# A change to a kernel

A Trainium2 kernel in raw Bass. Each change is traced through the code before it is run; then its result is given, and at the end why.

## The inputs

The reference program's inputs, by name, type and shape:

~~~text
L0_attn_x: float32 [8, 512, 256]
L0_attn_ln_w: float32 [256]
L0_attn_ln_b: float32 [256]
L0_attn_Wq: float32 [256, 256]
L0_attn_Wk: float32 [256, 256]
L0_attn_Wv: float32 [256, 512]
L0_attn_Wg: float32 [256, 512]
L0_attn_g_norm_w: float32 [128]
L0_attn_Wo: float32 [512, 256]
L0_ffn_wqkv: float32 [2, 256, 1536]
L0_ffn_q_scale: float32 [2, 64]
L0_ffn_k_scale: float32 [2, 64]
L0_ffn_wo: float32 [2, 512, 256]
L0_ffn_ln_g: float32 [2, 256]
L0_ffn_ln_b: float32 [2, 256]
L0_ffn_w1: float32 [2, 256, 1364]
L0_ffn_b1: float32 [2, 1364]
L0_ffn_w2: float32 [2, 682, 256]
L0_ffn_b2: float32 [2, 256]
L1_attn_W_DQ: float32 [256, 64]
L1_attn_W_UQ: float32 [64, 256]
L1_attn_W_QR: float32 [64, 128]
L1_attn_W_DKV: float32 [256, 64]
L1_attn_W_UK: float32 [64, 256]
L1_attn_W_UV: float32 [64, 256]
L1_attn_W_KR: float32 [256, 8]
L1_attn_W_O: float32 [256, 256]
L1_ffn_gate_w: float32 [256, 8]
L1_ffn_w1: float32 [8, 256, 1024]
L1_ffn_w2: float32 [8, 1024, 256]
~~~

## The kernel

This version passes the check below. Parts that the changes do not touch are left out, as marked.

~~~python
import concourse.bass as bass
from concourse import mybir
from contextlib import ExitStack
import numpy as np
F32 = mybir.dt.float32
BF16 = mybir.dt.bfloat16
I32 = mybir.dt.int32
ALU = mybir.AluOpType
ACT = mybir.ActivationFunctionType
AX = mybir.AxisListType
P = 128
B, T, D = 8, 512, 256
NT = T // P
# ... lines 14 to 93 left out
    at, cols, firsts, before = 0, [], [], []
# ... lines 95 to 120 left out
def block_layer(nc, I, l, x_d, S):
    AJ = {n: i for i, n in enumerate(act_jobs(l))}
    DJ = {n: i for i, n in enumerate(dve_jobs(l))}
# ... lines 124 to 126 left out
    with ctx:
# ... lines 128 to 183 left out
        prob = [qk[:, i, :] for i in range(3)]
        PT = [qk[:, 3, :], rot[:, 0, :]]
# ... lines 186 to 210 left out
            before = sb("before", [P, P])
# ... lines 212 to 226 left out
        rrec = sb("rrec", [P, 2 * NT, 4])
# ... lines 228 to 245 left out
        mmA = bsem("mmA")
        outA = bsem("outA")
        mmD = bsem("mmD")
        outD = bsem("outD")
# ... lines 250 to 256 left out
        rinv_rdy = bsem("rinv_rdy")
        qk_rdy = bsem("qk_rdy")
        mx_rdy = bsem("mx_rdy")
        rrec_rdy = bsem("rrec_rdy")
        p_rdy = bsem("p_rdy")
# ... lines 262 to 290 left out
        def _(sp):
# ... lines 292 to 300 left out
            if l:
                sp.dma_start(S["rows"][E * REG:E * REG + P, :], zrows[:]).then_inc(zero_in, 16)
                sp.dma_start(S["acc"][0:B * T, :].rearrange("(p n) c -> p n c", p=P), zrows[:, 0:D].unsqueeze(1).broadcast_to((P, B * T // P, D))).then_inc(zero_in, 16)
                sp.dma_start(S["acc"][B * T:B * T + P, :], zrows[:, 0:D]).then_inc(zero_in, 16)
            def batch(b, following):
# ... lines 306 to 311 left out
                for t in range(NT):
                    sp.wait_ge(outD, DJ["wo", t] + 1)
# ... lines 314 to 318 left out
                if l == 0:
                    sp.wait_ge(outD, DJ["w2", NT - 1] + 1)
                    sp.dma_start(S["cur"][b], cur[:]).then_inc(stores, 16)
                    sp.wait_ge(outD, DJ["rout", NT - 1] + 1)
                    sp.dma_start(S["s"][b], s_tm[:]).then_inc(stores, 16)
                    sp.wait_ge(stores, 32)
                else:
# ... lines 326 to 328 left out
                    sp.wait_ge(outD, DJ["lo", NT - 1] + 1)
# ... lines 330 to 349 left out
        def _(pe):
            na, nd = [0], [0]
            def slotA(name):
                k = AJ[name]
                assert k == na[0], (name, k, na[0])
                na[0] += 1
                if beforeA[k] > 0:
                    pe.wait_ge(outA, beforeA[k])
                return pA[:, colsA[k]]
            def slotD(name):
                k = DJ[name]
                assert k == nd[0], (name, k, nd[0])
                nd[0] += 1
                if beforeD[k] > 0:
                    pe.wait_ge(outD, beforeD[k])
                return pD[:, colsD[k]]
            def transposes(name, src, chunks):
# ... lines 367 to 369 left out
                last.then_inc(mmA, 1)
# ... lines 371 to 378 left out
            def latent_attention():
# ... lines 380 to 383 left out
                pe.wait_ge(outA, AJ["x1T", NT - 1] + 1)
# ... lines 385 to 396 left out
                pe.wait_ge(outD, DJ["lat",] + 1)
                for t in range(NT):
                    ps = slotA(("lv", t))
                    nc.tensor.matmul(ps[:, 0:D], latT[0:LAT, 1, tile_cols(t)], W["lWv"][:], start=True, stop=True).then_inc(mmA, 1)
# ... lines 401 to 408 left out
                def values(g):
                    pe.wait_ge(masked, 4 * g + 4)
                    pe.wait_ge(outA, AJ["lv", NT - 1] + 1)
# ... lines 412 to 416 left out
                    last.then_inc(mmA, 1)
                def by_token(g):
                    pe.wait_ge(outA, AJ["av", g] + 1)
# ... lines 420 to 449 left out
                pe.wait_ge(outD, DJ["aTM", LG - 1] + 1)
                for t in range(NT):
                    transposes(("attnT", t), lambda c: attn[:, t, c * P:(c + 1) * P], DC)
                for t in range(NT):
                    pe.wait_ge(outA, AJ["attnT", t] + 1)
                    ps = slotD(("lo", t))
                    project(ps[:, 0:D], lambda c: attnT[:, c, tile_cols(t)], lambda c: W["lWo"][:, c, :], DC).then_inc(mmD, 1)
            def v_product(t):
                ps = slotA(("v", t))
                project(ps[:, 0:512], shifted_lhs(t), lambda c: W["wqkv"][:, c, 1024:1536], DC).then_inc(mmA, 1)
            pe.wait_ge(loaded, 16 * len(names) + 16)
            pe.wait_ge(const_v, 1)
            with pe.Fori(0, B):
# ... lines 463 to 467 left out
                for t in range(NT):
                    if t + 1 < NT:
                        stream_transposes(t + 1)
                    pe.wait_ge(outA, AJ["curT" if l else "xT", t] + 1)
# ... lines 472 to 480 left out
                for t in range(NT):
                    if l == 0:
                        zl = lambda c: zT[:, c, tile_cols(t)]
                        pe.wait_ge(outA, AJ["zaT", t] + 1)
# ... lines 485 to 487 left out
                        project(ps[:, 0:RV], zl, lambda c: W["rWv"][:, c, :], DC).then_inc(mmA, 1)
# ... lines 489 to 492 left out
                for u in range(2 * NT + 3):
                    if u < 2 * NT:
                        t, hh = u // 2, u % 2
                        pe.wait_ge(outA, AJ["qkT", t] + 1)
                        ps = slotA(("S", u))
                        lo = 0 if t else 1
# ... lines 499 to 506 left out
                        last.then_inc(mmA, 1)
                    if 2 <= u < 2 * NT + 2:
                        w = u - 2
                        pe.wait_ge(p_rdy, w + 1)
# ... lines 511 to 516 left out
                    if u >= 3:
                        w = u - 3
                        t, hh = w // 2, w % 2
                        pe.wait_ge(outD, DJ["PT", w] + 1)
                        ps = slotD(("O", w))
                        lo = 0 if t else 1
# ... lines 523 to 534 left out
                for t in range(NT):
                    pe.wait_ge(outD, DJ["O", 2 * t + 1] + 1)
                    ps = slotD(("wo", t))
                    project(ps[:, 0:D], lambda c: oT[:, c, tile_cols(t)], lambda c: W["wo"][:, c, :], 4).then_inc(mmD, 1)
                if l == 0:
                    for t in range(NT):
                        pe.wait_ge(outA, AJ["rT", t] + 1)
# ... lines 542 to 555 left out
                        project(ps[:, 0:RV], lambda c: zT[:, c, tile_cols(t)], lambda c: W["rWg"][:, c, :], DC).then_inc(mmA, 1)
                        pe.wait_ge(outD, DJ["AT", t] + 1)
# ... lines 558 to 570 left out
                for c in range(NHC):
                    n = HSZ[c]
                    if c == 0:
                        pe.wait_ge(outA, AJ["zT", NT - 1] + 1)
                    ps = slotA(("g", c))
                    project(ps[0:n, 0:T], lambda k: W["w1"][:, k, HID + c * HCH:HID + c * HCH + n], lambda k: zT[:, k, :], DC).then_inc(mmA, 1)
# ... lines 577 to 581 left out
                for t in range(NT):
                    if t == 0:
                        pe.wait_ge(outD, DJ["a", NHC - 1] + 1)
# ... lines 585 to 587 left out
                if l == 0:
                    for t in range(NT):
                        pe.wait_ge(outA, AJ["roT", t] + 1)
# ... lines 591 to 598 left out
        def _(act):
            na = [0]
            def take(name):
                k = AJ[name]
                assert k == na[0], (name, k, na[0])
                na[0] += 1
                act.wait_ge(mmA, k + 1)
                return pA[:, colsA[k]]
# ... lines 607 to 612 left out
            def by_channel(name, t):
                ps = take(name)
                nc.scalar.copy(curT[:, :, 1 + t * P:1 + (t + 1) * P], ps[:, 0:D].rearrange("p (c n) -> p c n", c=DC)).then_inc(outA, 1)
            def latent_attention():
                for t in range(NT):
                    act.wait_ge(outD, DJ["w2", t] + 1)
# ... lines 619 to 621 left out
                for t in range(NT):
                    ps = take(("lv", t))
                    nc.scalar.copy(Vaug[:, t, :, 0:LDH], ps[:, 0:D].rearrange("p (h d) -> p h d", h=LH)).then_inc(outA, 1)
                def av(g):
                    ps = take(("av", g))
                    nc.scalar.copy(aT[:, g, :], ps[:, 0:T]).then_inc(outA, 1)
                def pad_keys(g, i):
                    r = slice(32 * i, 32 * i + 32)
                    nc.scalar.copy(Kpad[r, g % 2, i, :], KT[r, g, :]).then_inc(kpad, 1)
                act.wait_ge(outD, DJ["kc", 0] + 1)
                for i in range(4):
                    pad_keys(0, i)
                act.wait_ge(outD, DJ["rt",] + 1)
                nc.scalar.activation(rt[:, 1], rt[:, 0], ACT.Exp).then_inc(a_step, 1)
                for g in range(LG):
                    for i in range(4):
                        act.wait_ge(outD, DJ["sc", 4 * g + i] + 1)
                        ph = Pl[:, g % 2, i, :]
                        nc.scalar.activation(ph, ph, ACT.Exp, scale=1.0 / SQ24).then_inc(lexp, 1)
# ... lines 641 to 645 left out
                for t in range(NT):
                    ps = take(("attnT", t))
                    nc.scalar.copy(attnT[:, :, t * P:(t + 1) * P], ps[:, 0:D].rearrange("p (c n) -> p c n", c=DC)).then_inc(outA, 1)
            def v_copy(t):
                ps = take(("v", t))
                nc.scalar.copy(v_tm[:, t, :], ps[:, 0:512]).then_inc(outA, 1)
            def output_squares(t):
                act.wait_ge(outD, DJ["ro", t] + 1)
# ... lines 654 to 658 left out
            with act.Fori(0, B):
                by_channel(("curT" if l else "xT", 0), 0)
                for t in range(NT):
                    if t + 1 < NT:
                        by_channel(("curT" if l else "xT", t + 1), t + 1)
                    act.wait_ge(mmD, DJ["qk", t] + 1)
                    if t >= 2:
                        act.wait_ge(outD, DJ["qk", t - 2] + 1)
                    nc.scalar.activation(sq[:, t % 2, :], pD[:, colsD[DJ["qk", t]]], ACT.Square).then_inc(squares, 1)
# ... lines 668 to 672 left out
                for t in range(NT):
                    if l == 0:
                        ps = take(("rv", t))
                        nc.scalar.copy(rv[:, t, :], ps[:, 0:512]).then_inc(outA, 1)
# ... lines 677 to 679 left out
                    nc.scalar.copy(qkT[:, :, t * P:(t + 1) * P], ps[:].rearrange("p (c n) -> p c n", c=8)).then_inc(outA, 1)
                for u in range(2 * NT):
                    act.wait_ge(mx_rdy, u + 1)
                    if u >= 3:
                        act.wait_ge(mmD, DJ["PT", u - 3] + 1)
                    ps = take(("S", u))
                    lo = 0 if u // 2 else P
                    for i in range(4):
                        last = nc.scalar.activation(prob[u % 3][:, i * 256 + lo:(i + 1) * 256], ps[:, i * 256 + lo:(i + 1) * 256], ACT.Exp,
                                                    bias=mx[:, u, i:i + 1], accum_out=rsum[:, u, i:i + 1])
                    last.then_inc(outA, 1)
                    act.wait_ge(rrec_rdy, u + 1)
                    for i in range(4):
                        pi = prob[u % 3][:, i * 256 + lo:(i + 1) * 256]
                        last = nc.scalar.activation(pi, pi, ACT.Copy, scale=rrec[:, u, i:i + 1])
                    last.then_inc(p_rdy, 1)
                if l == 0:
                    for t in range(NT):
                        ps = take(("rT", t))
                        nc.scalar.copy(rqkT[:, :, t * P:(t + 1) * P], ps[:, 0:512].rearrange("p (c n) -> p c n", c=4)).then_inc(outA, 1)
# ... lines 700 to 706 left out
                for c in range(NHC):
                    n = HSZ[c]
                    if c >= 2:
                        act.wait_ge(outD, DJ["a", c - 2] + 1)
# ... lines 711 to 714 left out
                for t in range(0 if l else NT):
                    ps = take(("roT", t))
                    act.wait_ge(og_rdy, NT)
                    nc.scalar.copy(roT[:, :, t * P:(t + 1) * P], ps[:, 0:512].rearrange("p (c n) -> p c n", c=4)).then_inc(outA, 1)
# ... lines 719 to 724 left out
        def _(pool):
# ... lines 726 to 766 left out
            with pool.Fori(0, B) as b:
                for t in range(NT):
# ... lines 769 to 772 left out
                    nc.gpsimd.tensor_tensor(qk[:, t, :], qk[:, t, :], rot[:, t % 2, :], ALU.add).then_inc(rinv_rdy, 1)
                if l == 0:
                    for t in range(NT):
                        pool.wait_ge(outD, DJ["rqk", t] + 1)
# ... lines 777 to 783 left out
                if l:
                    norm_scale(0)
                    norm_scale(1)
                    for g in range(LG):
                        pool.wait_ge(outD, DJ["lq", g] + 1)
                        nc.gpsimd.tensor_tensor(QT[:, g, :], rm1[:, g % 2, :], rm2[:, g % 2, :], ALU.add).then_inc(lq_rdy, 1)
                    for h in range(LH):
# ... lines 791 to 795 left out
                        nc.gpsimd.tensor_tensor(pair, pair, tri[:].unsqueeze(1).broadcast_to((P, 2, P)), ALU.mult).then_inc(masked, 1)
# ... lines 797 to 812 left out
        def _(dve):
            nd, ns, nln = [0], [0], [0]
            def take(name):
                k = DJ[name]
                assert k == nd[0], (name, k, nd[0])
                nd[0] += 1
                dve.wait_ge(mmD, k + 1)
                return pD[:, colsD[k]]
# ... lines 821 to 826 left out
            def per_head(ap, n):
                return ap.unsqueeze(2).broadcast_to((P, ap.shape[1], n))
# ... lines 829 to 840 left out
            wide = lambda ap: ap.unsqueeze(2).broadcast_to((P, NT, E))
# ... lines 842 to 862 left out
            def router_weights():
                step(nc.vector.tensor_tensor(rt1[:, 6], rt1[:, 3], rt1[:, 4], ALU.add))
                step(nc.vector.reciprocal(rt1[:, 7], rt1[:, 6]))
                step(nc.vector.tensor_tensor(route[:, 2:4, :], rt1[:, 3:5], rt1[:, 7:8].broadcast_to((P, 2, NT)), ALU.mult))
            def router_ranks():
# ... lines 868 to 873 left out
                dve.wait_ge(outD, DJ["rank",] + 1)
            def router_rows():
# ... lines 876 to 880 left out
                nc.vector.tensor_copy(xn[:, :, D + 1:D + 2].bitcast(I32), token[:].unsqueeze(2))
                nc.vector.tensor_copy(xn[:, :, D:D + 1], route[:, 2, :].unsqueeze(2)).then_inc(weight_rdy, 1)
# ... lines 883 to 893 left out
            def latent_attention(batch):
# ... lines 895 to 904 left out
                dve.wait_ge(outD, DJ["kr",] + 1)
# ... lines 906 to 916 left out
                for h in range(LH):
                    g, i = h // 4, h % 4
                    if g >= 2 and i == 0:
                        dve.wait_ge(mmA, AJ["av", g - 2] + 1)
# ... lines 921 to 931 left out
                    elif h in (2, 4):
                        router_pick((h - 2) // 2)
                    elif h == 6:
                        router_weights()
                    elif h == 7:
                        router_ranks()
                    elif h == 9:
# ... lines 939 to 943 left out
                nc.vector.tensor_copy(xn[:, :, D:D + 1], route[:, 3, :].unsqueeze(2)).then_inc(weight_rdy, 1)
                by_token(LG - 1)
                for t in range(NT):
                    ps = take(("lo", t))
                    nc.vector.tensor_copy(s2[:, t, :], ps[:, 0:D]).then_inc(outD, 1)
            def by_token(g):
# ... lines 950 to 953 left out
                nc.vector.tensor_tensor(attn[:, :, 4 * g * LDH:4 * (g + 1) * LDH].rearrange("p t (h d) -> p t h d", h=4), pv[:, :, :, 0:LDH],
                                        rg.unsqueeze(3).broadcast_to((P, NT, 4, LDH)), ALU.mult).then_inc(outD, 1)
# ... lines 956 to 973 left out
            with dve.Fori(0, B) as b:
                for t in range(0 if l else NT):
                    ln_apply(t, [x_tm[:, t, :]], xn)
                def scale_qk(t):
                    dve.wait_ge(rinv_rdy, t + 1)
                    nc.vector.tensor_tensor(heads(qk[:, t, :], 16), heads(qk[:, t, :], 16), per_head(rinv[:, t, :], DH), ALU.mult).then_inc(qk_rdy, 1)
                for t in range(NT):
# ... lines 981 to 984 left out
                    if t >= 2:
                        dve.wait_ge(rinv_rdy, t - 1)
                    dve.wait_ge(squares, t + 1)
                    nc.vector.tensor_tensor(o1, pv, Ct[:, t].unsqueeze(2).broadcast_to((P, 2, 8, DH)), ALU.mult)
                    for s in range(2):
                        to, of = slice(32 * s, 32 * s + 32), slice(32 * (1 - s), 32 * (1 - s) + 32)
                        nc.vector.tensor_tensor(o2[:, :, :, to], pv[:, :, :, of], St[:, t, :, to].unsqueeze(2).broadcast_to((P, 2, 8, 32)), ALU.mult)
                    nc.vector.tensor_reduce(ssq[:, t, :], heads(sq[:, t % 2, :], 16), AX.X, ALU.add).then_inc(outD, 1)
                    dve.wait_ge(outD, DJ["qk", t] + 1)
# ... lines 994 to 1007 left out
                if l == 0:
                    for t in range(NT):
# ... lines 1010 to 1015 left out
                        elif t == 0:
                            dve.wait_ge(rinv_rdy, NT)
                        nc.vector.tensor_tensor(o1, pv, W["rC"][:, t].unsqueeze(2).broadcast_to((P, 8, 2, 32)), ALU.mult)
                        nc.vector.tensor_tensor(o2[:, :, 0, :], pv[:, :, 1, :], W["rS"][:, t, :, 0, :], ALU.mult)
                        nc.vector.tensor_tensor(o2[:, :, 1, :], pv[:, :, 0, :], W["rS"][:, t, :, 1, :], ALU.mult).then_inc(outD, 1)
                for u in range(2 * NT + 3):
                    if u < 2 * NT:
                        dve.wait_ge(mmA, AJ["S", u] + 1)
                        lo = 0 if u // 2 else P
                        nc.vector.tensor_reduce(mx[:, u, :], heads(pA[:, colsA[AJ["S", u]]], 4)[:, :, lo:256], AX.X, ALU.max, negate=True).then_inc(mx_rdy, 1)
                    if 2 <= u < 2 * NT + 2:
                        w = u - 2
                        k = 0 if w // 2 else 1
                        ps = take(("PT", w))
                        if l == 0 and w == 1:
                            dve.wait_ge(rqk_rdy, NT)
                        if w >= 2:
                            dve.wait_ge(mmD, DJ["O", w - 2] + 1)
                        nc.vector.tensor_copy(PT[w % 2].rearrange("p (h k q) -> p h k q", h=4, k=2)[:, :, k:2, :],
                                              ps.rearrange("p (h k q) -> p h k q", h=4, k=2)[:, :, k:2, :]).then_inc(outD, 1)
                    if u < 2 * NT:
                        dve.wait_ge(outA, AJ["S", u] + 1)
                        nc.vector.reciprocal(rrec[:, u, :], rsum[:, u, :]).then_inc(rrec_rdy, 1)
                    if u >= 3:
                        w = u - 3
                        t, hh = w // 2, w % 2
                        ps = take(("O", w))
# ... lines 1043 to 1062 left out
                if l == 0:
# ... lines 1064 to 1067 left out
                    def gate(t):
                        dve.wait_ge(rrs_rdy, t + 1)
                        dve.wait_ge(outA, AJ["rg", t] + 1)
# ... lines 1071 to 1073 left out
                    for t in range(NT):
                        ps = take(("AT", t))
                        nc.vector.tensor_tensor(AT[:, t % 2, :].rearrange("p (b a n) -> p b a n", b=2, a=2),
                                                ps[:].rearrange("p (b n) -> p b n", b=2)[:, :, 0:2 * P].rearrange("p b (a n) -> p b a n", a=2),
                                                tri[:].unsqueeze(1).unsqueeze(1).broadcast_to((P, 2, 2, P)), ALU.mult).then_inc(outD, 1)
# ... lines 1079 to 1099 left out
                for c in range(NHC):
                    n = HSZ[c]
                    ps = take(("a", c))
                    dve.wait_ge(outA, AJ["g", c] + 1)
# ... lines 1104 to 1138 left out
def latent_ring_a():
    j = []
    for b, here, ahead, behind in latent_stages():
# ... lines 1142 to 1164 left out
                j += [("attnT", b - 1, 0), ("attnT", b - 1, 1)]
            if c == 3 and ahead:
                j += [("qkT", b + 1, 2)]
            if c == 4 and ahead:
                j += [("qkT", b + 1, 3)]
# ... lines 1170 to 1177 stand in the diff
                j += [("lv", b, 0), ("lv", b, 1)]
            if u == 9 and here:
                j += [("av", b, 0)]
    return j
def latent_ring_d():
# ... lines 1183 to 1185 left out
    for b, here, ahead, behind in latent_stages():
# ... lines 1187 to 1191 left out
        for c in range(NHC):
            if here:
                j += [("a", b, c)]
            if c == 2 and behind:
                j += [("aTM", b - 1, 3), ("rank", b - 1)]
# ... lines 1197 to 1202 stand in the diff
                j += [("w2", b, 0), ("w2", b, 1)]
            if behind and u in (2, 3):
                j += [("lo", b - 1, u - 2)]
            if here and u == 4:
                j += [("lat", b), ("kr", b), ("rt", b)]
# ... lines 1208 to 1216 left out
WIDE = ("qkT", "S", "qk", "PT", "kr", "lq", "sc")
# ... lines 1218 to 1231 left out
def latent_layer(nc, I, x_d, S):
    l = 1
    ring_a, ring_d = latent_ring_a(), latent_ring_d()
    AJ = {n: i for i, n in enumerate(ring_a)}
    DJ = {n: i for i, n in enumerate(ring_d)}
    colsA, waitA, doneA = shared_ring(ring_a, ())
    colsD, waitD, doneD = shared_ring(ring_d, ())
    ctx = ExitStack()
    with ctx:
# ... lines 1241 to 1281 left out
        prob = [qk[:, i, :] for i in range(3)]
        PT = [PT_even[:], rot[:, 0, :]]
# ... lines 1284 to 1301 left out
        rrec = sb("rrec", [P, 2 * NT, 4])
# ... lines 1303 to 1307 left out
        before = sb("before", [P, P])
# ... lines 1309 to 1328 left out
        mmA = sem("mmA")
        mmD = sem("mmD")
        outA = sem("outA")
        outD = sem("outD")
# ... lines 1333 to 1336 left out
        rinv_rdy = sem("rinv_rdy")
        qk_rdy = sem("qk_rdy")
        mx_rdy = sem("mx_rdy")
        rrec_rdy = sem("rrec_rdy")
        p_rdy = sem("p_rdy")
# ... lines 1342 to 1361 left out
        def _(sp):
# ... lines 1363 to 1370 left out
            for b, here, ahead, behind in latent_stages():
                if here:
                    for t in range(NT):
                        sp.wait_ge(outD, doneD["wo", b, t // 2])
# ... lines 1375 to 1379 left out
                if here:
                    if behind:
                        sp.wait_ge(mmA, AJ["attnT", b - 1, 1] + 1)
# ... lines 1383 to 1389 left out
                if behind:
                    sp.wait_ge(outD, doneD["lo", b - 1, 1])
# ... lines 1392 to 1402 left out
        def _(pe):
            na, nd = [0], [0]
            def slotA(*name):
                k = AJ[name]
                assert k == na[0], (name, k, ring_a[na[0]])
                na[0] += 1
                if waitA[k][0] > 0:
                    pe.wait_ge(outA, waitA[k][0])
                return pA[:, colsA[k]]
            def slotD(*name):
                k = DJ[name]
                assert k == nd[0], (name, k, ring_d[nd[0]])
                nd[0] += 1
                if waitD[k][0] > 0:
                    pe.wait_ge(outD, waitD[k][0])
                return pD[:, colsD[k]]
# ... lines 1419 to 1424 left out
            def pair_transposes(name, b, i, src):
                ps = slotA(name, b, i)
# ... lines 1427 to 1429 left out
                last.then_inc(mmA, 1)
# ... lines 1431 to 1436 left out
            def qk_product(b, t):
                pe.wait_ge(outA, doneA["curT", b, t // 2])
                ps = slotA("qk", b, t)
                project(ps[:, 0:512], shifted_lhs(t), lambda c: W["wqkv"][:, c, 0:512], DC)
                project(ps[:, 512:1024], shifted_lhs(t), lambda c: W["wqkv"][:, c, 512:1024], DC).then_inc(mmA, 1)
            def v_product(b, t):
                ps = slotA("v", b, t)
                project(ps[:, 0:512], shifted_lhs(t), lambda c: W["wqkv"][:, c, 1024:1536], DC).then_inc(mmA, 1)
            def head_transposes(b, t):
                pe.wait_ge(qk_rdy, NT * b + t + 1)
                ps = slotA("qkT", b, t)
                for c in range(8):
                    last = nc.tensor.transpose(ps[:, c * P:(c + 1) * P], qk[:, t, c * P:(c + 1) * P], ident[:])
                last.then_inc(mmA, 1)
            def local_scores(b, u):
                t, hh = u // 2, u % 2
                pe.wait_ge(outA, doneA["qkT", b, t])
                ps = slotA("S", b, u)
                lo = 0 if t else 1
                for bank in range(2):
                    nc.tensor.matmul(ps[:, bank * 512:(bank + 1) * 512].rearrange("p (h k q) -> p h k q", h=2, k=2)[:, :, lo:2, :],
                                     identb[:], maskw[:, lo:2, :].unsqueeze(1).broadcast_to((P, 2, 2 - lo, P)), start=True, stop=False)
                for i in range(4):
                    h = 4 * hh + i
                    r = slice(64 * (h % 2), 64 * (h % 2) + 64)
                    last = nc.tensor.matmul(ps[:, place(i) * 256 + lo * P:(place(i) + 1) * 256], qkT[r, h // 2, tile_cols(t)],
                                            qkT[r, 4 + h // 2, (t - 1 + lo) * P:(t + 1) * P], start=False, stop=(i >= 2))
# ... lines 1464 to 1478 stand in the diff
                    for k in range(lo, 2):
                        for i in (2 * pr, 2 * pr + 1):
                            h = 4 * hh + i
                            last = nc.tensor.matmul(ps[64 * (i % 2):64 * (i % 2) + 64, pr * P:(pr + 1) * P],
                                                    v_tm[:, t - 1 + k, h * DH:(h + 1) * DH],
                                                    PT[w % 2][:, (2 * place(i) + k) * P:(2 * place(i) + k + 1) * P],
                                                    start=(k == lo), stop=(k == 1))
                last.then_inc(mmD, 1)
            def out_projection(b):
                for i in range(2):
                    pe.wait_ge(outD, doneD["O", b, 4 * i + 3])
                    ps = slotD("wo", b, i)
# ... lines 1491 to 1493 left out
            def up_projection(b, c):
                n = HSZ[c]
                if c == 0:
                    pe.wait_ge(outA, doneA["zT", b, 1])
                ps = slotA("g", b, c)
                project(ps[0:n, 0:T], lambda k: W["w1"][:, k, HID + c * HCH:HID + c * HCH + n], lambda k: zT[:, k, :], DC).then_inc(mmA, 1)
                ps = slotD("a", b, c)
                project(ps[0:n, 0:T], lambda k: W["w1"][:, k, c * HCH:c * HCH + n], lambda k: zT[:, k, :], DC).then_inc(mmD, 1)
            def down_projection(b):
                rows = [min(HCH, HSZ[c] + (c == NHC - 1)) for c in range(NHC)]
                pe.wait_ge(outD, doneD["a", b, NHC - 1])
                for i in range(2):
                    ps = slotD("w2", b, i)
# ... lines 1507 to 1509 left out
            def latent_projections(b):
                pe.wait_ge(outA, doneA["x1T", b, 1])
                xT = lambda c: x1T[:, c, :]
                ps = slotD("lat", b)
                project(ps[:, 0:T], lambda c: W["lWd"][:, c, :], xT, DC).then_inc(mmD, 1)
                ps = slotD("kr", b)
# ... lines 1516 to 1518 left out
                ps = slotD("rt", b)
# ... lines 1520 to 1522 left out
            def latent_values_in(b):
                pe.wait_ge(outD, doneD["lat", b])
                for i in range(2):
                    ps = slotA("lv", b, i)
# ... lines 1527 to 1529 left out
                    last.then_inc(mmA, 1)
            def keys_queries(b, g):
                pe.wait_ge(outD, doneD["lat", b])
                ps = slotD("kc", b, g)
                pq = slotD("lq", b, g)
# ... lines 1535 to 1537 left out
            def latent_scores(b, w, rounds):
                g, pr = w // 2, w % 2
                pe.wait_ge(lq_rdy, LG * b + g + 1)
                for r in rounds:
                    ps = slotD("sc", b, w, r)
# ... lines 1543 to 1548 left out
            def latent_values(b, g):
                pe.wait_ge(masked, PAIRS * b + 2 * g + 2)
                pe.wait_ge(outA, doneA["lv", b, 1])
                ps = slotA("av", b, g)
# ... lines 1553 to 1556 left out
                last.then_inc(mmA, 1)
            def by_token(b, g):
                pe.wait_ge(outA, doneA["av", b, g])
                ps = slotD("aTM", b, g)
# ... lines 1561 to 1563 left out
            def latent_output(b, i):
                pe.wait_ge(outA, doneA["attnT", b, 1])
                ps = slotD("lo", b, i)
# ... lines 1567 to 1569 left out
            def ranks(b):
                pe.wait_ge(chosen, b + 1)
                ps = slotD("rank", b)
# ... lines 1573 to 1577 left out
            for b, here, ahead, behind in latent_stages():
# ... lines 1579 to 1611 left out
                for c in range(NHC):
# ... lines 1613 to 1621 left out
                    if c == 3 and behind:
                        pe.wait_ge(outD, doneD["aTM", b - 1, 3])
# ... lines 1624 to 1659 left out
        def _(act):
            na = [0]
            def takeA(*name):
                k = AJ[name]
                assert k == na[0], (name, k, ring_a[na[0]])
                na[0] += 1
                act.wait_ge(mmA, k + 1)
                return pA[:, colsA[k]]
# ... lines 1668 to 1671 left out
            def stream_in(b, i):
                ps = takeA("curT", b, i)
                nc.scalar.copy(curT[:, :, 1 + 2 * i * P:1 + 2 * (i + 1) * P], two_tiles(ps)).then_inc(outA, 1)
            def qk_in(b, t):
                ps = takeA("qk", b, t)
                if t == NT - 1 and b >= 3:
                    act.wait_ge(s2_kept, 16 * (b - 2))
                nc.scalar.copy(qk[:, t, :], ps).then_inc(raw_rdy, 1)
# ... lines 1680 to 1682 left out
            def v_copy(b, t):
                ps = takeA("v", b, t)
                nc.scalar.copy(v_tm[:, t, :], ps).then_inc(outA, 1)
            def heads_in(b, t):
                ps = takeA("qkT", b, t)
                nc.scalar.copy(qkT[:, :, t * P:(t + 1) * P], ps.rearrange("p (c n) -> p c n", c=8)).then_inc(outA, 1)
# ... lines 1689 to 1695 stand in the diff
                lo = 0 if u // 2 else P
                for i in range(4):
# ... lines 1698 to 1712 stand in the diff
                    last = nc.scalar.activation(zT[:, c, pair_cols(i)], two_tiles(ps)[:, c, :], ACT.Identity,
                                                bias=W["ln"][:, 1, c:c + 1], scale=W["ln"][:, 0, c:c + 1])
                last.then_inc(outA, 1)
            def gelu(b, c):
                n = HSZ[c]
                ps = takeA("g", b, c)
                if b > 0 or c >= 2:
                    act.wait_ge(outD, doneD["a", b, c - 2] if c >= 2 else doneD["a", b - 1, NHC - 1])
                nc.scalar.activation(gl[c % 2][0:n], ps[0:n, 0:T], ACT.Gelu, bias=W["b1"][0:n, 1, c:c + 1]).then_inc(outA, 1)
            def final_silu(b):
                for t in range(NT):
                    act.wait_ge(outD, doneD["w2", b, t // 2])
                    nc.scalar.activation(z[:, t, :], cur[b % 2][:, t, :], ACT.Silu).then_inc(fin_silu, 1)
            def tokens_in(b, i):
                ps = takeA("x1T", b, i)
                nc.scalar.copy(x1T[:, :, pair_cols(i)], two_tiles(ps)).then_inc(outA, 1)
            def values_in(b, i):
                ps = takeA("lv", b, i)
                nc.scalar.copy(Vaug[:, 2 * i:2 * i + 2, :, 0:LDH], ps.rearrange("p (t h d) -> p t h d", t=2, h=LH)).then_inc(outA, 1)
            def latent_exp(b, w):
                act.wait_ge(outD, doneD["sc", b, w, 2])
                ph = Pl[:, w % SLOTS].rearrange("p h n -> p (h n)")
                nc.scalar.activation(ph, ph, ACT.Exp, scale=1.0 / SQ24).then_inc(lexp, 1)
            def values_out(b, g):
                ps = takeA("av", b, g)
                nc.scalar.copy(aT[:, g % 2, :], ps).then_inc(outA, 1)
            def attn_in(b, i):
                ps = takeA("attnT", b, i)
                if i == 0 and b + 2 < B:
                    act.wait_ge(ssq_rdy, NT * (b + 3))
                nc.scalar.copy(attnT[:, :, pair_cols(i)], two_tiles(ps)).then_inc(outA, 1)
            def router_exp(b):
                act.wait_ge(outD, doneD["rt", b])
                nc.scalar.activation(rt[:, 1], rt[:, 0], ACT.Exp).then_inc(r_exp, 1)
            act.wait_ge(const_p, 1)
            for b, here, ahead, behind in latent_stages():
# ... lines 1749 to 1781 left out
                    if c == 3 and ahead:
                        heads_in(b + 1, 2)
                    if c == 4 and ahead:
                        heads_in(b + 1, 3)
# ... lines 1786 to 1793 stand in the diff
                        final_silu(b)
                    if here and u == 4:
                        tokens_in(b, 0)
                        tokens_in(b, 1)
                    if here and u == 5:
# ... lines 1799 to 1804 left out
        def _(pool):
# ... lines 1806 to 1838 left out
                pool.wait_ge(var, b + 1)
                nc.gpsimd.tensor_tensor(rs[:], ve[:], half[:, 0:NT], ALU.pow).then_inc(rstd, 1)
            def rotary_sum(b, t):
                pool.wait_ge(rot_rdy, NT * b + t + 1)
                nc.gpsimd.tensor_tensor(qk[:, t, :], qk[:, t, :], rot[:, t % 2, :], ALU.add)
# ... lines 1844 to 1854 stand in the diff
            def causal(b, w):
                pool.wait_ge(lexp, PAIRS * b + w + 1)
                ph = Pl[:, w % SLOTS]
                tri2 = tri[:].unsqueeze(1).broadcast_to((P, 2, P))
                nc.gpsimd.tensor_tensor(ph[:, :, 0:P], ph[:, :, 0:P], tri2, ALU.mult)
                nc.gpsimd.tensor_tensor(ph[:, :, 512:640], ph[:, :, 512:640], tri2, ALU.mult)
                both = ph[:, :, 896:1152].rearrange("p h (a n) -> p h a n", a=2)
                nc.gpsimd.tensor_tensor(both, both, tri2.unsqueeze(1).broadcast_to((P, 2, 2, P)), ALU.mult).then_inc(masked, 1)
# ... lines 1863 to 1869 left out
            for b, here, ahead, behind in latent_stages():
# ... lines 1871 to 1877 left out
                    if behind:
                        causal(b - 1, 4 + t)
                    if ahead:
                        head_norms(b + 1, t)
                if behind:
# ... lines 1883 to 1890 stand in the diff
                        query_sum(b, (u - 4) // 2)
                    if here and u >= 7:
                        causal(b, u - 7)
        @block.vector
        def _(dve):
            nd, ns = [0], [0]
            def take(*name):
                k = DJ[name]
                assert k == nd[0], (name, k, ring_d[nd[0]])
                nd[0] += 1
                dve.wait_ge(mmD, k + 1)
                return pD[:, colsD[k]]
# ... lines 1903 to 1908 left out
            def per_head(ap, n):
                return ap.unsqueeze(2).broadcast_to((P, ap.shape[1], n))
# ... lines 1911 to 1917 left out
            def ln_apply(t, parts, out, norm):
                for i, ap in enumerate(parts):
                    n = D // len(parts)
                    last = nc.vector.scalar_tensor_tensor(out=out[:, t, i * n:(i + 1) * n], in0=ap, scalar=mv[:, t, 0:1], in1=rs[:, t:t + 1].broadcast_to((P, n)),
                                                          op0=ALU.subtract, op1=ALU.mult)
                last.then_inc(norm, 1)
            wide = lambda ap: ap.unsqueeze(2).broadcast_to((P, NT, E))
            def rotary_parts(b, t):
# ... lines 1926 to 1928 left out
                if t >= 2:
                    dve.wait_ge(rinv_rdy, NT * b + t - 1)
                for s in range(2):
                    to, of = slice(32 * s, 32 * s + 32), slice(32 * (1 - s), 32 * (1 - s) + 32)
                    last = nc.vector.tensor_tensor(o2[:, :, :, to], o1[:, :, :, of], St[:, t, :, to].unsqueeze(2).broadcast_to((P, 2, 8, 32)), ALU.mult)
                step(last)
                nc.vector.tensor_tensor(o1, o1, Ct[:, t].unsqueeze(2).broadcast_to((P, 2, 8, DH)), ALU.mult).then_inc(rot_rdy, 1)
                dve.wait_ge(outA, doneA["qk", b, t])
                step(nc.vector.tensor_reduce(ssq[:, t, :], heads(sq[:, t % 2, :], 16), AX.X, ALU.add))
                nc.vector.tensor_tensor(ssq[:, t, :], ssq[:, t, :], tiny[:].broadcast_to((P, 16)), ALU.max).then_inc(ssq_rdy, 1)
            def scale_qk(b, t):
                dve.wait_ge(rinv_rdy, NT * b + t + 1)
                nc.vector.tensor_tensor(heads(qk[:, t, :], 16), heads(qk[:, t, :], 16), per_head(rinv[:, t, :], DH), ALU.mult).then_inc(qk_rdy, 1)
            def local_max(b, u):
                dve.wait_ge(mmA, AJ["S", b, u] + 1)
                lo = 0 if u // 2 else P
                nc.vector.tensor_reduce(mx[:, u, :], heads(pA[:, colsA[AJ["S", b, u]]], 4)[:, :, lo:256], AX.X, ALU.max, negate=True).then_inc(mx_rdy, 1)
# ... lines 1946 to 1951 stand in the diff
                nc.vector.tensor_copy(oT[:, 2 * hh:2 * hh + 2, t * P:(t + 1) * P], ps[:, 0:256].rearrange("p (c n) -> p c n", c=2)).then_inc(outD, 1)
            def attention_out(b):
                for i in range(2):
                    ps = take("wo", b, i)
                    c = cur[b % 2][:, 2 * i:2 * i + 2, :]
# ... lines 1957 to 1967 left out
            def gate_up(b, c):
                n = HSZ[c]
                ps = take("a", b, c)
                dve.wait_ge(outA, doneA["g", b, c])
# ... lines 1972 to 1997 left out
            def shared_key(b):
# ... lines 1999 to 2003 left out
                dve.wait_ge(outD, doneD["kr", b])
# ... lines 2005 to 2013 left out
            def clipped(b, w, rounds):
                if w >= SLOTS:
                    dve.wait_ge(mmA, AJ["av", b, (w - SLOTS) // 2] + 1)
# ... lines 2017 to 2020 left out
            def by_token(b, g):
# ... lines 2022 to 2027 left out
                nc.vector.tensor_tensor(attn[:, :, 4 * g * LDH:4 * (g + 1) * LDH].rearrange("p t (h d) -> p t h d", h=4), pv[:, :, :, 0:LDH],
                                        rg.unsqueeze(3).broadcast_to((P, NT, 4, LDH)), ALU.mult).then_inc(outD, 1)
            def latent_out(b, i):
                ps = take("lo", b, i)
# ... lines 2032 to 2055 left out
            def router_weights(b):
                step(nc.vector.tensor_tensor(rt1[:, 6], rt1[:, 3], rt1[:, 4], ALU.add))
                step(nc.vector.reciprocal(rt1[:, 7], rt1[:, 6]))
                step(nc.vector.tensor_tensor(route[:, 2:4, :], rt1[:, 3:5], rt1[:, 7:8].broadcast_to((P, 2, NT)), ALU.mult))
            def router_ranks(b):
# ... lines 2061 to 2066 left out
                dve.wait_ge(outD, doneD["rank", b])
# ... lines 2068 to 2075 left out
            def row_ends(b, k):
                if k:
                    dve.wait_ge(scattered[k - 1], 16 * NT * (b + 1))
                nc.vector.tensor_copy(xn[:, :, D + 1:D + 2].bitcast(I32), token[:].unsqueeze(2))
                nc.vector.tensor_copy(xn[:, :, D:D + 1], route[:, 2 + k, :].unsqueeze(2)).then_inc(weight_rdy, 1)
# ... lines 2081 to 2088 left out
            for b, here, ahead, behind in latent_stages():
# ... lines 2090 to 2129 left out
                        router_ranks(b - 1)
                        router_rows(b - 1)
                        row_ends(b - 1, 0)
                    if c == 5 and behind:
                        row_ends(b - 1, 1)
# ... lines 2135 to 2144 stand in the diff
                        ffn_out(b, 0)
                        gated_sum(b, 0)
                        gated_sum(b, 1)
                        ffn_out(b, 1)
                    if behind and u in (2, 3):
# ... lines 2150 to 2168 left out
def block_moe(nc, I, S, out_d):
    ctx = ExitStack()
    with ctx:
# ... lines 2172 to 2202 left out
        py = [ctx.enter_context(nc.psum_tensor(f"m_py{i}", [P, 512], F32)) for i in range(2)]
# ... lines 2204 to 2324 left out
        def _(act):
            for u in range(NTILES + 1):
# ... lines 2327 to 2333 left out
                if u >= 1:
# ... lines 2335 to 2338 left out
                    nc.scalar.activation(y[:, w % NY, :], py[w % 2][:, 0:D], ACT.Copy, scale=xin[:, w % NX, D:D + 1]).then_inc(yc, 1)
# ... lines 2340 to 2343 left out
        def _(dve):
# ... lines 2345 to 2349 left out
            by_expert = lambda ap: ap.unsqueeze(1).broadcast_to((P, NTILES, E))
            dve.wait_ge(const, 1)
            dve.wait_ge(cl, 16)
            step(nc.vector.tensor_tensor(full[:], cnt[:].unsqueeze(2).broadcast_to((P, E, NK)), k128[:].unsqueeze(1).broadcast_to((P, E, NK)), ALU.is_gt))
# ... lines 2354 to 2357 left out
            step(nc.vector.tensor_tensor(past[:], jot[:].unsqueeze(2).broadcast_to((P, NTILES, E)), by_expert(end[:, 1:E + 1]), ALU.is_ge))
# ... lines 2359 to 2423 left out
def arrange(a):
# ... lines 2425 to 2450 left out
    r["w_qks"] = np.broadcast_to(qs[None], (P,) + qs.shape)
# ... lines 2452 to 2487 left out
~~~

## The check

Each version is built for the chip and then run in the instruction-level simulator with its race detector on. The run must end, and the outputs must be finite and agree with the reference within bounds. A version can fail by a data race, a semaphore race, a deadlock, NaN or inf, wrong values, a read of memory that it has not written, or a refusal by the build. The simulator fills memory that was never written with NaN and refuses most reads of bytes that still belong to an earlier tile. The race detector takes semaphore waits and drains, with what follows from them, as order. Queue order serves between TensorE's matmuls and transposes, except in the row-tile case below; on another engine it does not order a compute instruction's write after an earlier compute instruction's read, whatever the distance. It also counts as data races, when nothing orders them, two engines on one PSUM bank and 32-partition quadrant, reads included; two matmuls from different row tiles of one tiling mode into one bank and quadrant; and two Pool instructions in which different Q7 cores both read or both write the same 16 partitions, the cores being counted from each operand's start partition. A wait on an engine's compute instruction covers its earlier compute instructions. Most reads of SBUF or PSUM bytes last written under another tensor's name are refused, padding included.

## Change 1, to the kernel above

~~~diff
--- before.py
+++ after.py
@@ -1170,8 +1170,6 @@
         for u in range(2 * NT + 2):
             if ahead and u < 2 * NT:
                 j += [("S", b + 1, u)]
-            if ahead and u >= 2:
-                j += [("PT", b + 1, u - 2)]
             if u == 4 and here:
                 j += [("x1T", b, 0), ("x1T", b, 1)]
             if u == 5 and here:
@@ -1197,6 +1195,8 @@
         for u in range(2 * NT + 3):
             if here and 6 < u < 11:
                 j += [("sc", b, u - 7, 2)]
+            if ahead and 2 <= u < 2 * NT + 2:
+                j += [("PT", b + 1, u - 2)]
             if ahead and u >= 3:
                 j += [("O", b + 1, u - 3)]
             if here and u == 1:
@@ -1464,15 +1464,15 @@
                 last.then_inc(mmA, 1)
             def local_transposes(b, w):
                 pe.wait_ge(p_rdy, 2 * NT * b + w + 1)
-                ps = slotA("PT", b, w)
+                ps = slotD("PT", b, w)
                 for i in range(4):
                     for k in range(0 if w // 2 else 1, 2):
                         last = nc.tensor.transpose(ps[:, (2 * i + k) * P:(2 * i + k + 1) * P],
                                                    prob[w % 3][:, i * 256 + k * P:i * 256 + (k + 1) * P], ident[:])
-                last.then_inc(mmA, 1)
+                last.then_inc(mmD, 1)
             def local_values(b, w):
                 t, hh = w // 2, w % 2
-                pe.wait_ge(outA, doneA["PT", b, w])
+                pe.wait_ge(outD, doneD["PT", b, w])
                 ps = slotD("O", b, w)
                 lo = 0 if t else 1
                 for pr in range(2):
@@ -1689,7 +1689,7 @@
             def local_exp(b, u):
                 act.wait_ge(mx_rdy, 2 * NT * b + u + 1)
                 if u >= 3:
-                    act.wait_ge(mmA, AJ["PT", b, u - 3] + 1)
+                    act.wait_ge(mmD, DJ["PT", b, u - 3] + 1)
                 else:
                     act.wait_ge(mmA, AJ["qkT", b, u] + 1)
                 ps = takeA("S", b, u)
@@ -1698,15 +1698,13 @@
                     last = nc.scalar.activation(prob[u % 3][:, i * 256 + lo:(i + 1) * 256], ps[:, i * 256 + lo:(i + 1) * 256], ACT.Exp,
                                                 bias=mx[:, u, i:i + 1], accum_out=rsum[:, u, i:i + 1])
                 last.then_inc(outA, 1)
-            def local_turned(b, w):
-                k = 0 if w // 2 else 1
-                ps = takeA("PT", b, w)
-                if w == 1:
-                    act.wait_ge(rinv_rdy, NT * b + 3)
-                elif w >= 2:
-                    act.wait_ge(mmD, DJ["O", b, w - 2] + 1)
-                nc.scalar.copy(PT[w % 2].rearrange("p (h k q) -> p h k q", h=4, k=2)[:, :, k:2, :],
-                               ps.rearrange("p (h k q) -> p h k q", h=4, k=2)[:, :, k:2, :]).then_inc(outA, 1)
+            def local_scale(b, u):
+                lo = 0 if u // 2 else P
+                act.wait_ge(rrec_rdy, 2 * NT * b + u + 1)
+                for i in range(4):
+                    pi = prob[u % 3][:, i * 256 + lo:(i + 1) * 256]
+                    last = nc.scalar.activation(pi, pi, ACT.Copy, scale=rrec[:, u, i:i + 1])
+                last.then_inc(p_rdy, 1)
             def norm_in(b, i):
                 ps = takeA("zT", b, i)
                 for c in range(DC):
@@ -1786,8 +1784,7 @@
                 for u in range(2 * NT + 3):
                     if ahead and u < 2 * NT:
                         local_exp(b + 1, u)
-                    if ahead and 2 <= u < 2 * NT + 2:
-                        local_turned(b + 1, u - 2)
+                        local_scale(b + 1, u)
                     if here and 7 <= u:
                         latent_exp(b, u - 7)
                     if here and u == 1:
@@ -1844,11 +1841,6 @@
             def head_norms(b, t):
                 pool.wait_ge(ssq_rdy, NT * b + t + 1)
                 nc.gpsimd.tensor_tensor(rinv[:, t, :], ssq[:, t, :], half[:], ALU.pow).then_inc(rinv_rdy, 1)
-            def scale_probabilities(b, u):
-                pool.wait_ge(rrec_rdy, 2 * NT * b + u + 1)
-                lo = 0 if u // 2 else P
-                pi = prob[u % 3].rearrange("p (h n) -> p h n", h=4)[:, :, lo:256]
-                nc.gpsimd.tensor_tensor(pi, pi, rrec[:, u, :].unsqueeze(2).broadcast_to((P, 4, 256 - lo)), ALU.mult).then_inc(p_rdy, 1)
             def query_sum(b, g):
                 pool.wait_ge(outD, doneD["lq", b, g])
                 nc.gpsimd.tensor_tensor(QT[:, g % 2, :], rm[:, 0, :], rm[:, 1, :], ALU.add).then_inc(lq_rdy, 1)
@@ -1883,8 +1875,6 @@
                     scatter_rows(b - 1, 0)
                     scatter_rows(b - 1, 1)
                 for u in range(2 * NT + 3):
-                    if ahead and u < 2 * NT:
-                        scale_probabilities(b + 1, u)
                     if here and u == 2:
                         reciprocal_roots(var_x, rstd_x, b)
                     if here and u in (5, 6, 8):
@@ -1946,6 +1936,13 @@
             def local_reciprocal(b, u):
                 dve.wait_ge(outA, doneA["S", b, u])
                 nc.vector.reciprocal(rrec[:, u, :], rsum[:, u, :]).then_inc(rrec_rdy, 1)
+            def local_turned(b, w):
+                k = 0 if w // 2 else 1
+                ps = take("PT", b, w)
+                if w == 1:
+                    dve.wait_ge(rinv_rdy, NT * b + 3)
+                nc.vector.tensor_copy(PT[w % 2].rearrange("p (h k q) -> p h k q", h=4, k=2)[:, :, k:2, :],
+                                      ps.rearrange("p (h k q) -> p h k q", h=4, k=2)[:, :, k:2, :]).then_inc(outD, 1)
             def local_out(b, w):
                 t, hh = w // 2, w % 2
                 ps = take("O", b, w)
@@ -2135,10 +2132,12 @@
                 for u in range(2 * NT + 3):
                     if ahead and u < 2 * NT:
                         local_max(b + 1, u)
-                    if ahead and 1 <= u < 2 * NT + 1:
-                        local_reciprocal(b + 1, u - 1)
+                    if ahead and u < 2 * NT:
+                        local_reciprocal(b + 1, u)
                     if here and 6 < u < 11:
                         clipped(b, u - 7, (2,))
+                    if ahead and 2 <= u < 2 * NT + 2:
+                        local_turned(b + 1, u - 2)
                     if ahead and u >= 3:
                         local_out(b + 1, u - 3)
                     if here and u == 1:
~~~

### Trace

1. The hunks, in order.
   - `latent_ring_a` loses the `("PT", b+1, u-2)` jobs.
   - `latent_ring_d` gains them for 2 <= u < 10, after `("sc", b, u-7, 2)` and before `("O", b+1, u-3)`.
   - PE: `local_transposes` uses `slotD` and increments `mmD`; `local_values` waits on `doneD["PT", b, w]`.
   - ACT: `local_exp` waits on `mmD` for PT u-3. `local_turned` goes and `local_scale` comes, reading `rrec`, scaling `prob` in place and incrementing `p_rdy`. The loop calls it after `local_exp`.
   - Pool: `scale_probabilities` and its call go.
   - DVE: `local_turned` is added (pD to PT, `outD`); `local_reciprocal` moves from u-1 to u; the loop calls `local_turned` between `clipped` and `local_out`.

2. Ring keys and counts. With NT = 4, ring D adds w = 0 at u = 2 through w = 7 at u = 9, eight jobs per batch. DVE calls `local_turned` under the same condition, in the order `clipped`, `local_turned`, `local_out`, matching `sc`, `PT`, `O`. At u = 7: sc(0,2), PT(5), O(4). At u = 10: sc(3,2), no PT, O(7). DVE's `take` assertion agrees. PE's loop body (1624 to 1659) is left out, so its call order of `latent_scores` and `local_transposes` cannot be checked; no printed line contradicts sc before PT. ACT no longer takes PT, in agreement with ring A. `DJ["PT", ...]` exists for the ACT wait.

3. Banks. PT is in `WIDE`, so it spans 1024 fp32 columns, two banks. Both rings are laid out by `shared_ring` from their lists, and `slotD` waits on `outD` by `waitD[k][0]`. Does every D consumer increment `outD` once for PT? The tensor copy ends in `.then_inc(outD, 1)`. The copy reads one PSUM input on VectorE, which is legal. PE does not write the slot again until `outD` covers the evacuation, so the collision rule of the Trainium skill's "PSUM — Partial Sum Buffer" (two engines on one bank and quadrant) is kept by that wait.

4. `prob` reuse. exp(3) writes prob[0]. PE read prob[0] in PT(0), whose `mmD` increment is now awaited: `act.wait_ge(mmD, DJ["PT", b, u - 3] + 1)`. At u = 7, prob[1] was read by PT(4), awaited likewise. For u < 3 the `qkT` wait covers head transposes of qk[:, u]. No hole inside a batch.

5. `prob` against the next batch's `qk_in`. ACT formerly passed through `takeA("PT", b, 7)`, which ordered it after PE's read; that is gone. May ACT overwrite qk[:, 0] while PE still reads prob[0] for PT(6)? `qk_in` starts with `takeA("qk", b, t)`, waiting on `mmA` of a PE product issued a stage later than PT(7). Matmuls complete in program order, and the check counts a wait as covering PE's earlier instructions. Ordered, and the same wait covers v_tm through `takeA("v", ...)` after O(7).

6. In-place scaling on ACT. exp(u) writes `prob[u % 3]` and rsum[:, u] and increments `outA`. DVE waits `doneA["S", b, u]`, takes the reciprocal and increments `rrec_rdy`. ACT waits for 8b+u+1, then reads prob and `rrec`. For b = 0, u = 0 that is 1; for u = 7 it is 8. DVE saw exp complete, so read-after-write on ACT is closed through DVE. The `scale=rrec[:, u, i:i+1]` operand is a [P,1] SBUF scalar. The columns from lo on are exactly those that exp wrote; the transposes read k >= 1 for w < 2, the same 128 columns per head.

7. `rrec`, `rsum` and `mx` across batches. DVE rewrites rrec[:, u] only after `outA` of the next batch's exp(u), which ACT issues after scale(u) of this one. Does an ACT increment cover that earlier read? The check says a wait covers an engine's earlier instructions. ACT rewrites rsum[:, u] after having waited for DVE's `rrec_rdy`. mx is rewritten by DVE after the same chain through ACT. All three close.

8. PT buffers. The old ACT code waited for `mmD` of O(w-2); the DVE version has no such line. At u = 4 DVE writes PT[0] for w = 2, last read by O(0). `local_out(b + 1, 0)` ran at u = 3 and `take("O", 0)` waited on `mmD` past it. At u = 9, w = 7 needs O(5), taken at u = 8. For w = 0 of the next batch, O(7) was taken at u = 10 and O(6) at u = 9. So the omitted wait is implied by `take`.

9. PT[1] is rot[:, 0, :]. At w = 1 DVE waits `rinv_rdy` NT*b+3, which comes from head_norms(b, 2), behind Pool's rotary_sum(b, 2), the last reader of rot[:, 0]. Later `rotary_parts` on DVE rewrites it after O(7) was taken. Writer and name stay within `rot`; columns read for w = 1 are only k = 1, which were written.

10. PE side: O(w) waits `doneD["PT", b, w]`. PT(0) at u = 2 is copied by DVE at u = 2, O(0) comes at u = 3. The copy into PT precedes its increment. Fine.

11. Deadlock by earlier reciprocal. DVE at u: max needs S(u), reciprocal needs exp(u), exp(u) needs mx(u) and PT(u-3), issued at u-1. PT(u-3) needs p_rdy(u-3), needing rrec(u-3) from DVE step u-3. At u = 3: PT(0) went out at u = 2. ACT tails: `final_silu` at u = 1 waits on w2, which DVE gives in its own step 1; `tokens_in` at u = 4 needs PE's tail 4, which follows S(4). PE's PT slot may wait for earlier ring D jobs, which DVE releases before turning PT. Each dependency points to an earlier step or an earlier call of the same step.

12. Removed Pool waits. Do `causal`, `query_sum` or `reciprocal_roots` lean on `rrec_rdy`? Each has its own wait (`lexp`, `outD` of lq, `var`). In the last stage with `here`, without `ahead`, Pool had no scaling calls at all, yet the same accesses ran. query_sum(2) at u = 8 comes after all scalings; its QT guard is `doneD["lq", b, 2]`. `head_norms` waits `ssq_rdy`. Nothing opens.

13. Weighing. The riskiest new access is DVE's write of PT[w % 2] without the O(w-2) wait, closed by `take("O", w-2)` one step earlier. Next is ACT's `qk_in` over prob, closed by `takeA("qk", ...)`. What remains is the unprinted PE order against the ring assertion and the slot arithmetic of `shared_ring`. The forecast is a pass.

Verdict before the run: it passes the check (chance of passing: 83 in 100).

### Result

The version passed the check. It also gave the right result on a Trainium2 chip.

## Why change 1 passed

A near version deadlocked:

~~~text
DeadlockException: Deadlock detected!
simulate(): machine quiescent with 20 timeline(s) still parked — deadlock:
  core 0 I-1514: parked on SemWait { wait: SyncWait { sync_type: semaphore, id: 158, ant_name: Some("L1_outD"), wait_mode: sem_ge_imm, wait_value: Some(17), wait_reg: None }, receive_overhead_ns: 0 }
  core 0 I-1941: parked on SemWait { wait: SyncWait { sync_type: semaphore, id: 158, ant_name: Some("L1_outD"), wait_mode: sem_ge_imm, wait_value: Some(1), wait_reg: None }, receive_overhead_ns: 12 }
[cut]
~~~

From that version to this one:

~~~diff
--- before.py
+++ after.py
@@ -1470,5 +1470,5 @@
                         last = nc.tensor.transpose(ps[:, (2 * i + k) * P:(2 * i + k + 1) * P],
                                                    prob[w % 3][:, i * 256 + k * P:i * 256 + (k + 1) * P], ident[:])
-                last.then_inc(mmA, 1)
+                last.then_inc(mmD, 1)
             def local_values(b, w):
                 t, hh = w // 2, w % 2
~~~

The change moves the `PT` transposes from ring A to ring D. DVE now starts `local_turned` with `ps = take("PT", b, w)`, that is `dve.wait_ge(mmD, k + 1)`, and ACT's `local_exp` waits on `mmD` too. The producer must therefore count in the same ring: `last.then_inc(mmD, 1)` after the transposes. This rule comes from the code: each ring D job raises `mmD` once, because the wait value is its index plus one.

The near version keeps `mmA` there. `latent_stages` and part of ring D's list are left out, but the first stage likely has only the `ahead` jobs, so `PT` of u = 2 is likely ring D's job 0. DVE waits for `mmD` 1. The next `mmD` increment is in `local_values`, behind `pe.wait_ge(outD, doneD["PT", b, w])`, which needs DVE's copy. That is a cycle.

The message fits. I-1941 waits for `L1_outD` 1, likely that PE wait, so no D job was ever released. I-1514 waits for 17: eight `PT` and eight `O` jobs make 16, and the first `wo` makes 17, likely SP's `sp.wait_ge(outD, doneD["wo", b, t // 2])`. The message names neither engine, and its other parked lines are cut.

The trace in hindsight. The forecast was right. Step 11 decided it: it followed max, exponential, reciprocal, transpose and copy and found every dependency pointing backwards. The gap is that step 3 counted the consumer's `outD` increment but nowhere was the producer's `mmD` increment counted against `take`; only step 1 noted it, and step 4 used it. Step 8's omitted `O` wait is sound: `take("O", 0)` at u = 3 precedes the write at u = 4. Steps 2, 5, 9 and 11 leaned in part on left-out lines, among them the PE call order and the Pool order before `head_norms`. The pass settles for this build and simulation the doubts that step 13 kept about that PE order and `shared_ring`.

To carry over. When a job moves from one counted ring to another, check that its slot, its producer's increment, its consumer's increment and every wait on either all name the new ring, starting with the ring's first job.
